# A change to a kernel

A Trainium2 kernel in Tile for eight cores. Each change is traced through the code before it is run; then its result is given, and at the end why.

## The inputs

From the reference program:

~~~python
kernel_name = 'mk_adj_resnorm_d1_adj_r2_5202cc'
~~~

The reference program's inputs, by name, type and shape, before any split over the cores:

~~~text
x: bfloat16 [128, 128, 384]
adj: bfloat16 [128, 128, 128]
L0_gnn_wq: bfloat16 [384, 384]
L0_gnn_bq: bfloat16 [384]
L0_gnn_wk: bfloat16 [384, 384]
L0_gnn_bk: bfloat16 [384]
L0_gnn_wv: bfloat16 [384, 384]
L0_gnn_bv: bfloat16 [384]
L0_gnn_wo: bfloat16 [384, 384]
L0_gnn_bo: bfloat16 [384]
L0_gnn_w1: bfloat16 [384, 1536]
L0_gnn_b1: bfloat16 [1536]
L0_gnn_w2: bfloat16 [1536, 384]
L0_gnn_b2: bfloat16 [384]
L0_gnn_alpha1: bfloat16 [384]
L0_gnn_gamma1: bfloat16 [384]
L0_gnn_alpha2: bfloat16 [384]
L0_gnn_gamma2: bfloat16 [384]
~~~

## The kernel

This version passes the check below.

~~~python
from concourse import bass, mybir
from concourse.libnrt import (
    PhysicalAddress,
    get_dma_mask_from_physical,
    logical_to_physical_core_id,
)
from concourse.masks import make_identity
BF = mybir.dt.bfloat16
F32 = mybir.dt.float32
ACTF = mybir.ActivationFunctionType
ALU = mybir.AluOpType
AX = mybir.AxisListType
ENG = mybir.EngineType
NB = 16
G = 4
NG = NB // G
NL = 2
D = 384
H = 8
DH = 48
FF = 1536
KT = 3
FT = 12
SCALE = DH**-0.5
ROOT_D = D**0.5
def input_shard_spec():
    return {}
def _phys(logical, node):
    return logical_to_physical_core_id(logical, node, trn_type="TRN2")
def kernel(tc, ins, outs):
    nc = tc.nc
    V, S, P, T = nc.vector, nc.scalar, nc.gpsimd, nc.tensor
    out = outs[0]
    w = {k[7:]: v for k, v in ins.items() if k.startswith("L0_gnn_")}
    x_in, adj_in = ins["x"], ins["adj"]
    import contextlib
    with contextlib.ExitStack() as es:
        cst = es.enter_context(tc.sbuf_pool(name="cst", bufs=1))
        big = es.enter_context(tc.sbuf_pool(name="big", bufs=2))
        wk2 = es.enter_context(tc.sbuf_pool(name="wk2", bufs=2))
        sm = es.enter_context(tc.sbuf_pool(name="sm", bufs=8))
        ps = es.enter_context(tc.psum_pool(name="ps", bufs=8))
        def bank():
            return ps.tile([128, 512], F32, name="bank")
        def half(tile):
            return tile[:].bitcast(BF)
        rx = cst.tile([128, 7, NL, D], BF, name="rx")
        dpool = es.enter_context(tc.tile_pool(name="dpool", bufs=1, space=bass.MemoryType.DRAM))
        rxd = dpool.tile([7, NB - NL, 128, D], BF, name="rxd")
        res = cst.tile([128, NB, D], BF, name="res")
        x_all = cst.tile([128, NB, D], BF, name="x_all")
        adj_all = cst.tile([128, NB, 128], BF, name="adj_all")
        ident = cst.tile([128, 128], BF, name="ident")
        pid = nc.sync.partition_id()
        def load_x(lo, hi):
            nc.sync.dma_start(out=x_all[:, lo:hi, :],
                              in_=x_in[bass.ds(pid * NB + lo, hi - lo)].rearrange("b p d -> p b d"))
        def load_adj(lo, hi):
            nc.sync.dma_start(out=adj_all[:, lo:hi, :],
                              in_=adj_in[bass.ds(pid * NB + lo, hi - lo)].rearrange("b p d -> p b d"))
        def wload(name, kt, n, eng):
            t = cst.tile([128, kt, n], BF, name=name + "_sb")
            eng.dma_start(out=t[:], in_=w[name].rearrange("(k p) n -> p k n", p=128))
            return t
        vec = cst.tile([28, 128], BF, name="vec")
        V.memset(vec[:], 0.0)
        V.memset(vec[0:1, :].rearrange("o (g c) -> o g c", c=32)[:, :, :16], 1.0)
        warm = cst.tile([128, 512], BF, name="warm")
        V.memset(warm[:], 0.0)
        wqd = wload("wq", KT, D, nc.scalar)
        for i, nme in enumerate(("bq", "bk")):
            lo = 22 + 3 * i
            nc.scalar.dma_start(out=vec[lo : lo + 2, :].rearrange("t (g c) -> t g c", c=32),
                                in_=w[nme].rearrange("(t g e) -> t g e", t=2, e=DH)[:, :, :32])
            nc.scalar.dma_start(out=vec[lo + 2 : lo + 3, :].rearrange("o (g j c) -> o g j c", j=2, c=16),
                                in_=w[nme].rearrange("(o j g e) -> o g j e", o=1, j=2, e=DH)[:, :, :, 32:])
        make_identity(nc, ident[:])
        load_x(0, 2)
        load_x(2, 4)
        wkd = wload("wk", KT, D, nc.sync)
        load_adj(0, 4)
        wv = wload("wv", KT, D, nc.sync)
        for i, nme in enumerate(("alpha1", "gamma1", "bv")):
            P.dma_start(out=vec[13 + 3 * i : 16 + 3 * i, :], in_=w[nme].rearrange("(t c) -> t c", c=128))
        P.dma_start(out=vec[1:13, :], in_=w["b1"].rearrange("(t c) -> t c", c=128))
        wo = wload("wo", KT, D, nc.sync)
        def bcast(name):
            t = cst.tile([128, D], BF, name=name + "_b")
            nc.sync.dma_start(out=t[:], in_=w[name][:].partition_broadcast(128))
            return t
        bo_b = bcast("bo")
        load_x(4, 8)
        load_adj(4, 8)
        al1_b = bcast("alpha1")
        ga1_b = bcast("gamma1")
        b2_b = bcast("b2")
        w1 = wload("w1", KT, FF, nc.sync)
        w2 = wload("w2", FT, D, nc.sync)
        al2_b = bcast("alpha2")
        ga2_b = bcast("gamma2")
        for g in range(2, NG):
            load_x(g * G, g * G + G)
            load_adj(g * G, g * G + G)
        mhalf = cst.tile([128, 1], F32, name="mhalf")
        V.memset(mhalf[:], -0.5)
        tick = cst.tile([128, 1], F32, name="tick")
        S.activation(tick[:], mhalf[:], ACTF.Exp)
        wps = bank()
        for _ in range(9):
            T.matmul(wps[:], warm[:, :128], warm[:], start=True, stop=True)
        wqp = cst.tile([128, KT, 3, 128], BF, name="wqp")
        wkp = cst.tile([128, KT, 3, 128], BF, name="wkp")
        def permute(wp, wd):
            src = wd[:].rearrange("p k (h e) -> p k h e", e=DH)
            V.tensor_copy(wp[:, :, 0:2, :].rearrange("p k t (g c) -> p k (t g) c", c=32), src[:, :, :, :32])
            dst = wp[:, :, 2, :].rearrange("p k (g j c) -> p k g j c", j=2, c=16)
            for j in range(2):
                V.tensor_copy(dst[:, :, :, j, :], src[:, :, 4 * j : 4 * j + 4, 32:])
        vtb = cst.tile([128, 28], BF, name="vtb")
        vt = cst.tile([128, 28], F32, name="vt")
        modd = cst.tile([128, 1], F32, name="modd")
        bqs = cst.tile([128, 3], F32, name="bqs")
        def consts_vt():
            tp = bank()
            T.transpose(half(tp)[:, :28], vec[:], ident[:28, :28])
            V.tensor_copy(vtb[:], half(tp)[:, :28])
            V.tensor_copy(vt[:], half(tp)[:, :28])
        def consts_qk():
            tp = bank()
            T.transpose(half(tp)[:, :28], vec[:], ident[:28, :28])
            V.tensor_copy(vt[:, 22:28], half(tp)[:, 22:28])
            V.tensor_copy(vt[:, 0:1], half(tp)[:, 0:1])
            V.tensor_scalar(out=bqs[:], in0=vt[:, 22:25], scalar1=SCALE, scalar2=None, op0=ALU.mult)
            V.tensor_scalar(out=modd[:], in0=vt[:, 0:1], scalar1=-1.0, scalar2=1.0, op0=ALU.mult, op1=ALU.add)
        bo_c = cst.tile([128, D], F32, name="bo_c")
        b1c = cst.tile([128, FT], F32, name="b1c")
        gb_b = cst.tile([128, D], BF, name="gb_b")
        al2_f = cst.tile([128, D], F32, name="al2_f")
        def consts_late():
            tp = bank()
            T.transpose(half(tp)[:, :28], vec[:], ident[:28, :28])
            V.tensor_copy(vtb[:, 1:22], half(tp)[:, 1:22])
            V.tensor_copy(vt[:, 1:22], half(tp)[:, 1:22])
            p = bank()
            for k in range(KT):
                T.matmul(p[:, :D], vtb[:, 19 + k : 20 + k].to_broadcast([128, 128]), wo[:, k, :],
                         start=k == 0, stop=k == KT - 1)
            V.tensor_add(bo_c[:], p[:, :D], bo_b[:])
            V.tensor_add(gb_b[:], ga1_b[:], b2_b[:])
        def consts_ffn():
            p2 = bank()
            for f in range(FT):
                for k in range(KT):
                    T.matmul(p2[:, f : f + 1], w1[:, k, f * 128 : (f + 1) * 128], vtb[:, 16 + k : 17 + k],
                             start=k == 0, stop=k == KT - 1)
            V.tensor_add(b1c[:], vt[:, 1:13], p2[:, :FT])
            for k in range(KT):
                V.tensor_scalar(out=w1[:, k, :], in0=w1[:, k, :], scalar1=vt[:, 13 + k : 14 + k], scalar2=None,
                                op0=ALU.mult)
            V.tensor_scalar(out=al2_f[:], in0=al2_b[:], scalar1=ROOT_D, scalar2=None, op0=ALU.mult)
        def inv_root(dst, src, eps):
            P.tensor_scalar(out=dst[:], in0=src, scalar1=eps, scalar2=None, op0=ALU.add)
            P.tensor_tensor(out=dst[:], in0=dst[:], in1=mhalf[:], op=ALU.pow)
        st = {}
        rl_all = cst.tile([128, NB, H], F32, name="rl_all")
        et_all = cst.tile([128, NB, 128], BF, name="et_all")
        vs = []
        for i in range(8):
            v = cst.tile([128, H, DH + 1], BF, name=f"v{i}")
            P.memset(v[:, :, DH : DH + 1], 1.0)
            vs.append(v)
        def stage_ax(g, k):
            d = st.setdefault(g, {})
            if k == 0:
                d["xT"] = big.tile([128, KT, 512], BF, name="xT")
                d["qT"] = big.tile([128, 3, 512], BF, name="qT")
                d["kT"] = big.tile([128, 4, 512], BF, name="kT")
                d["x1T"] = big.tile([128, KT, 512], BF, name="x1T")
            tp = bank()
            for b in range(G):
                T.transpose(half(tp)[:, b * 128 : (b + 1) * 128], x_all[:, g * G + b, k * 128 : (k + 1) * 128],
                            ident[:])
            V.tensor_copy(d["xT"][:, k, :], half(tp)[:, :512])
        def stage_aj(g):
            tp = bank()
            for b in range(G):
                T.transpose(half(tp)[:, b * 128 : (b + 1) * 128], adj_all[:, g * G + b, :], ident[:])
            S.activation(et_all[:, g * G : (g + 1) * G, :].rearrange("p b k -> p (b k)"), half(tp)[:, :512], ACTF.Exp)
        def stage_aq(g, t):
            d = st[g]
            p = bank()
            for k in range(KT):
                T.matmul(p[:], wqp[:, k, t, :], d["xT"][:, k, :], start=k == 0, stop=k == KT - 1)
            S.activation(d["qT"][:, t, :], p[:], ACTF.Identity, bias=bqs[:, t : t + 1], scale=SCALE)
        def stage_ak(g, t):
            d = st[g]
            p = bank()
            for k in range(KT):
                T.matmul(p[:], wkp[:, k, t, :], d["xT"][:, k, :], start=k == 0, stop=k == KT - 1)
            bias = vt[:, 25 + t : 26 + t]
            if t < 2:
                V.tensor_scalar(out=d["kT"][:, t, :], in0=p[:], scalar1=bias, scalar2=None, op0=ALU.add)
            else:
                V.tensor_scalar(out=d["kT"][:, 2, :], in0=p[:], scalar1=bias, scalar2=vt[:, 0:1], op0=ALU.add,
                                op1=ALU.mult)
                V.tensor_scalar(out=d["kT"][:, 3, :], in0=p[:], scalar1=bias, scalar2=modd[:], op0=ALU.add,
                                op1=ALU.mult)
        def stage_av(g, b):
            p = bank()
            for k in range(KT):
                T.matmul(p[:, :D], st[g]["xT"][:, k, b * 128 : (b + 1) * 128], wv[:, k, :], start=k == 0,
                         stop=k == KT - 1)
            S.activation(vs[(g * G + b) % 8][:, :, :DH], p[:, :D].rearrange("p (h c) -> p h c", c=DH), ACTF.Copy)
        bt = {}
        def stage_b1(i0):
            d = st[i0 // G]
            sp = [bank() for _ in range(4)]
            for b in range(2):
                cs = slice((i0 + b) % G * 128, ((i0 + b) % G + 1) * 128)
                for j in range(2):
                    for g in range(4):
                        r = slice(32 * g, 32 * g + 32)
                        o = sp[g][:, (b * 2 + j) * 128 : (b * 2 + j + 1) * 128]
                        T.matmul(o, d["kT"][r, j, cs], d["qT"][r, j, cs], start=True, stop=False,
                                 tile_position=(32 * g, 0))
                    for g in range(4):
                        r = slice(32 * g, 32 * g + 32)
                        o = sp[g][:, (b * 2 + j) * 128 : (b * 2 + j + 1) * 128]
                        T.matmul(o, d["kT"][r, 2 + j, cs], d["qT"][r, 2, cs], start=False, stop=True,
                                 tile_position=(32 * g, 0))
            pe = wk2.tile([128, 4, 2, 2, 128], BF, name="pe")
            for g in range(4):
                S.activation(pe[:, g].rearrange("p b j q -> p (b j q)"), sp[g][:], ACTF.Exp)
            for b in range(2):
                pr = wk2.tile([128, 4, 2, 128], BF, name="pr", bufs=4)
                bt[i0 + b] = {"pr": pr}
                V.tensor_tensor(out=pr[:], in0=pe[:, :, b],
                                in1=et_all[:, i0 + b, :].unsqueeze(1).unsqueeze(1).to_broadcast([128, 4, 2, 128]),
                                op=ALU.mult)
        def stage_b2a(i):
            e = bt[i]
            e["xb"] = xb = wk2.tile([128, D], F32, name="xb", bufs=4)
            P.tensor_tensor(out=xb[:], in0=x_all[:, i, :], in1=bo_c[:], op=ALU.add)
            cx = bank()
            v = vs[i % 8]
            for h in range(H):
                T.matmul(cx[:, h * 49 : (h + 1) * 49], e["pr"][:, h % 4, h // 4, :], v[:, h, :],
                         start=True, stop=True)
            c3 = cx[:, : H * 49].rearrange("p (h c) -> p h c", c=49)
            rl = rl_all[:, i, :]
            V.reciprocal(rl, c3[:, :, DH])
            e["cxn"] = cxn = wk2.tile([128, H, DH], BF, name="cxn")
            V.tensor_tensor(out=cxn[:], in0=c3[:, :, :DH], in1=rl.unsqueeze(2).to_broadcast([128, H, DH]), op=ALU.mult)
        def stage_b2b(i):
            e = bt[i]
            ct = bank()
            cf = e["cxn"][:].rearrange("p h c -> p (h c)")
            for k in range(KT):
                T.transpose(half(ct)[:, k * 128 : (k + 1) * 128], cf[:, k * 128 : (k + 1) * 128], ident[:])
            e["cT"] = cT = wk2.tile([128, D], BF, name="cT")
            V.tensor_copy(cT[:], half(ct)[:, :D])
        def stage_b3(i):
            e = bt[i]
            ao = bank()
            for k in range(KT):
                T.matmul(ao[:, :D], e["cT"][:, k * 128 : (k + 1) * 128], wo[:, k, :], start=k == 0, stop=k == KT - 1)
            r = wk2.tile([128, D], F32, name="r")
            V.tensor_tensor(out=r[:], in0=ao[:, :D], in1=e["xb"][:], op=ALU.add)
            sq = wk2.tile([128, D], BF, name="sq")
            ss = sm.tile([128, 1], F32, name="ss")
            S.activation(sq[:], r[:], ACTF.Square, accum_out=ss[:])
            rs = sm.tile([128, 1], F32, name="rs")
            inv_root(rs, ss[:], 1e-6 * D)
            e["rn"] = rn = wk2.tile([128, D], BF, name="rn")
            P.tensor_scalar(out=rn[:], in0=r[:], scalar1=rs[:], scalar2=ROOT_D, op0=ALU.mult, op1=ALU.mult)
        def stage_b4(i):
            e, d = bt.pop(i), st[i // G]
            cs = slice(i % G * 128, (i % G + 1) * 128)
            rt = bank()
            for k in range(KT):
                T.transpose(half(rt)[:, k * 128 : (k + 1) * 128], e["rn"][:, k * 128 : (k + 1) * 128], ident[:])
            V.tensor_copy(d["x1T"][:, :, cs], half(rt)[:, :D].rearrange("p (k q) -> p k q", k=KT))
            rr = wk2.tile([128, D], BF, name="rr", bufs=12)
            d["rr", i] = rr
            P.tensor_tensor(out=rr[:], in0=e["rn"][:], in1=al1_b[:], op=ALU.mult)
            P.tensor_tensor(out=rr[:], in0=rr[:], in1=gb_b[:], op=ALU.add)
        def stage_c(g, f):
            d = st[g]
            if f == 0:
                d["hT"] = big.tile([128, FT, 512], BF, name="hT")
            p = bank()
            for k in range(KT):
                T.matmul(p[:], w1[:, k, f * 128 : (f + 1) * 128], d["x1T"][:, k, :], start=k == 0, stop=k == KT - 1)
            S.activation(d["hT"][:, f, :], p[:], ACTF.Silu, bias=b1c[:, f : f + 1])
        def stage_d(i):
            d = st[i // G]
            cs = slice(i % G * 128, (i % G + 1) * 128)
            y = bank()
            for f in range(FT):
                T.matmul(y[:, :D], d["hT"][:, f, cs], w2[:, f, :], start=f == 0, stop=f == FT - 1)
            xg = wk2.tile([128, D], BF, name="xg")
            V.tensor_tensor(out=xg[:], in0=x_all[:, i, :], in1=ga2_b[:], op=ALU.add)
            s = wk2.tile([128, D], F32, name="s")
            V.tensor_tensor(out=s[:], in0=y[:, :D], in1=d["rr", i][:], op=ALU.add)
            sq = wk2.tile([128, D], BF, name="sq")
            ss = sm.tile([128, 1], F32, name="ss")
            S.activation(sq[:], s[:], ACTF.Square, accum_out=ss[:])
            rs = sm.tile([128, 1], F32, name="rs")
            inv_root(rs, ss[:], 1e-6 * D)
            z = wk2.tile([128, D], BF, name="z")
            V.scalar_tensor_tensor(out=z[:], in0=s[:], scalar=rs[:], in1=al2_f[:], op0=ALU.mult, op1=ALU.mult)
            u = wk2.tile([128, D], BF, name="u")
            V.tensor_tensor(out=u[:], in0=z[:], in1=xg[:], op=ALU.add)
            bs = sm.tile([128, 6], F32, name="bs")
            V.bn_stats(out=bs[:], in_=u[:])
            mv = sm.tile([128, 2], F32, name="mv")
            V.bn_aggr(out=mv[:], in_=bs[:])
            rs3 = sm.tile([128, 1], F32, name="rs3")
            inv_root(rs3, mv[:, 1:2], 1e-5)
            V.tensor_scalar(out=res[:, i, :], in0=u[:], scalar1=mv[:, 0:1], scalar2=rs3[:], op0=ALU.subtract,
                            op1=ALU.mult)
        chunks = [(0, 4), (4, 8), (8, 12), (12, 14), (14, 16)]
        def landing(r, lo, hi):
            if lo >= NB - NL:
                return rx[:, r, lo - NB + NL : hi - NB + NL, :]
            return rxd[r, lo:hi].rearrange("b p d -> p b d")
        def landed(lo, hi):
            return rx[:, :, lo - NB + NL : hi - NB + NL, :] if lo >= NB - NL else rxd[:, lo:hi]
        def send(cc, c):
            lo, hi = chunks[c]
            for arm in tc.SwitchCoreId([ENG.Pool], n=256):
                rank, node = arm.logical % 8, arm.node_id_4
                base = arm.logical - rank
                if rank:
                    dst = _phys(base, node)
                    pa = PhysicalAddress.from_phys(dst, node_id=node)
                    cc.remote_dma(landing(rank - 1, lo, hi), res[:, lo:hi, :], remote_sem=cc.sems[c], pid=pa.pnc,
                                  routing_id=pa.rid, dma_engine_mask=get_dma_mask_from_physical(int(arm) % 128, dst))
                else:
                    n = sum(bin(get_dma_mask_from_physical(_phys(base + r, node), int(arm) % 128)).count("1")
                            for r in range(1, 8))
                    cc.wait_entry_barrier(synchronizes=[])
                    cc.wait_inc(cc.sems[c], n, acquire=[landed(lo, hi)])
        def store(c):
            lo, hi = chunks[c]
            for arm in tc.SwitchCoreId([ENG.SP], n=256):
                if arm.logical % 8 == 0:
                    nc.sync.dma_start(out=out[lo:hi].rearrange("b p d -> p b d"), in_=res[:, lo:hi, :])
                    for r in range(1, 8):
                        nc.sync.dma_start(out=out[r * NB + lo : r * NB + hi].rearrange("b p d -> p b d"),
                                          in_=landing(r - 1, lo, hi))
        with tc.collective(replica_groups=[list(range(8))], shared_outs=[rx[:], rxd[:]], sems=len(chunks)) as cc:
            send_after = {hi - 1: c for c, (lo, hi) in enumerate(chunks)}
            def dd(i):
                if 0 <= i < NB:
                    stage_d(i)
                    if i in send_after:
                        send(cc, send_after[i])
            with contextlib.nullcontext():
                for k in range(KT):
                    stage_ax(0, k)
                permute(wqp, wqd)
                consts_qk()
                permute(wkp, wkd)
                for t in range(3):
                    stage_aq(0, t)
                    stage_ak(0, t)
                stage_aj(0)
                for b in range(G):
                    stage_av(0, b)
                A = [("x", 0), ("x", 1), ("x", 2), ("j",), ("k", 0), ("q", 0), ("k", 1), ("q", 1), ("k", 2), ("q", 2),
                     ("v", 0), ("v", 1), ("v", 2), ("v", 3)]
                fa = {"x": stage_ax, "j": stage_aj, "k": stage_ak, "q": stage_aq, "v": stage_av}
                slot_a = [2, 2, 1, 1, 1, 1, 1, 1, 1, 1, 1, 1]
                for g in range(NG + 2):
                    units = list(A) if g + 1 < NG else []
                    def next_a():
                        if units:
                            u = units.pop(0)
                            fa[u[0]](g + 1, *u[1:])
                    if g < NG:
                        stage_b1(g * G)
                    dd((g - 2) * G + 2)
                    if g < NG:
                        stage_b1(g * G + 2)
                    dd((g - 2) * G + 3)
                    if g == 0:
                        consts_late()
                    if g == 1:
                        consts_ffn()
                    for s in range(FT):
                        if 0 <= g - 1 < NG:
                            stage_c(g - 1, s)
                        if g < NG:
                            for n in range(G):
                                i, o = g * G + n, s - 2 * n
                                if o == 0:
                                    stage_b2a(i)
                                if o == 1:
                                    stage_b2b(i)
                                if o == 2:
                                    stage_b3(i)
                                if o == 5:
                                    stage_b4(i)
                        for _ in range(slot_a[s]):
                            next_a()
                    dd((g - 1) * G)
                    dd((g - 1) * G + 1)
            for c in range(len(chunks)):
                store(c)
~~~

## The check

Each version is built for the chip and then run in the instruction-level simulator with its race detector on. The run must end, and the outputs must be finite and agree with the reference within bounds. A version can fail by a data race, a semaphore race, a deadlock, NaN or inf, wrong values, a read of memory that it has not written, or a refusal by the build. The simulator fills memory that was never written with NaN and refuses most reads of bytes that still belong to an earlier tile. Tile gives a tile its slot at its first write; tiles of one tag take their slots in the order in which the code first writes them, while other ready work may be reordered; a deadlock over slots is found when the kernel is built. The race detector takes semaphore waits and drains, with what follows from them, as order. Queue order serves between TensorE's matmuls and transposes, except in the row-tile case below; on another engine it does not order a compute instruction's write after an earlier compute instruction's read, whatever the distance. It also counts as data races, when nothing orders them, two engines on one PSUM bank and 32-partition quadrant, reads included; two matmuls from different row tiles of one tiling mode into one bank and quadrant; and two Pool instructions in which different Q7 cores both read or both write the same 16 partitions, the cores being counted from each operand's start partition. A wait on an engine's compute instruction covers its earlier compute instructions. Most reads of SBUF or PSUM bytes last written under another tensor's name are refused, padding included.

## Change 1, to the kernel above

~~~diff
--- before.py
+++ after.py
@@ -80,9 +80,7 @@
         wkd = wload("wk", KT, D, nc.sync)
         load_adj(0, 4)
         wv = wload("wv", KT, D, nc.sync)
-        for i, nme in enumerate(("alpha1", "gamma1", "bv")):
-            P.dma_start(out=vec[13 + 3 * i : 16 + 3 * i, :], in_=w[nme].rearrange("(t c) -> t c", c=128))
-        P.dma_start(out=vec[1:13, :], in_=w["b1"].rearrange("(t c) -> t c", c=128))
+        nc.sync.dma_start(out=vec[19:22, :], in_=w["bv"].rearrange("(t c) -> t c", c=128))
         wo = wload("wo", KT, D, nc.sync)
         def bcast(name):
             t = cst.tile([128, D], BF, name=name + "_b")
@@ -91,16 +89,20 @@
         bo_b = bcast("bo")
         load_x(4, 8)
         load_adj(4, 8)
+        nc.sync.dma_start(out=vec[13:16, :], in_=w["alpha1"].rearrange("(t c) -> t c", c=128))
+        nc.sync.dma_start(out=vec[16:19, :], in_=w["gamma1"].rearrange("(t c) -> t c", c=128))
+        nc.sync.dma_start(out=vec[1:13, :], in_=w["b1"].rearrange("(t c) -> t c", c=128))
         al1_b = bcast("alpha1")
         ga1_b = bcast("gamma1")
         b2_b = bcast("b2")
         w1 = wload("w1", KT, FF, nc.sync)
+        load_x(8, 12)
+        load_adj(8, 12)
         w2 = wload("w2", FT, D, nc.sync)
         al2_b = bcast("alpha2")
         ga2_b = bcast("gamma2")
-        for g in range(2, NG):
-            load_x(g * G, g * G + G)
-            load_adj(g * G, g * G + G)
+        load_x(12, 16)
+        load_adj(12, 16)
         mhalf = cst.tile([128, 1], F32, name="mhalf")
         V.memset(mhalf[:], -0.5)
         tick = cst.tile([128, 1], F32, name="tick")
@@ -120,11 +122,6 @@
         vt = cst.tile([128, 28], F32, name="vt")
         modd = cst.tile([128, 1], F32, name="modd")
         bqs = cst.tile([128, 3], F32, name="bqs")
-        def consts_vt():
-            tp = bank()
-            T.transpose(half(tp)[:, :28], vec[:], ident[:28, :28])
-            V.tensor_copy(vtb[:], half(tp)[:, :28])
-            V.tensor_copy(vt[:], half(tp)[:, :28])
         def consts_qk():
             tp = bank()
             T.transpose(half(tp)[:, :28], vec[:], ident[:28, :28])
@@ -139,15 +136,18 @@
         def consts_late():
             tp = bank()
             T.transpose(half(tp)[:, :28], vec[:], ident[:28, :28])
-            V.tensor_copy(vtb[:, 1:22], half(tp)[:, 1:22])
-            V.tensor_copy(vt[:, 1:22], half(tp)[:, 1:22])
+            V.tensor_copy(vtb[:, 19:22], half(tp)[:, 19:22])
             p = bank()
             for k in range(KT):
                 T.matmul(p[:, :D], vtb[:, 19 + k : 20 + k].to_broadcast([128, 128]), wo[:, k, :],
                          start=k == 0, stop=k == KT - 1)
             V.tensor_add(bo_c[:], p[:, :D], bo_b[:])
+        def consts_ffn():
+            tp = bank()
+            T.transpose(half(tp)[:, :28], vec[:], ident[:28, :28])
+            V.tensor_copy(vtb[:, 1:19], half(tp)[:, 1:19])
+            V.tensor_copy(vt[:, 1:19], half(tp)[:, 1:19])
             V.tensor_add(gb_b[:], ga1_b[:], b2_b[:])
-        def consts_ffn():
             p2 = bank()
             for f in range(FT):
                 for k in range(KT):
@@ -280,7 +280,7 @@
             for k in range(KT):
                 T.transpose(half(rt)[:, k * 128 : (k + 1) * 128], e["rn"][:, k * 128 : (k + 1) * 128], ident[:])
             V.tensor_copy(d["x1T"][:, :, cs], half(rt)[:, :D].rearrange("p (k q) -> p k q", k=KT))
-            rr = wk2.tile([128, D], BF, name="rr", bufs=12)
+            rr = wk2.tile([128, D], BF, name="rr", bufs=14)
             d["rr", i] = rr
             P.tensor_tensor(out=rr[:], in0=e["rn"][:], in1=al1_b[:], op=ALU.mult)
             P.tensor_tensor(out=rr[:], in0=rr[:], in1=gb_b[:], op=ALU.add)
@@ -368,22 +368,20 @@
                 stage_aj(0)
                 for b in range(G):
                     stage_av(0, b)
-                A = [("x", 0), ("x", 1), ("x", 2), ("j",), ("k", 0), ("q", 0), ("k", 1), ("q", 1), ("k", 2), ("q", 2),
-                     ("v", 0), ("v", 1), ("v", 2), ("v", 3)]
                 fa = {"x": stage_ax, "j": stage_aj, "k": stage_ak, "q": stage_aq, "v": stage_av}
-                slot_a = [2, 2, 1, 1, 1, 1, 1, 1, 1, 1, 1, 1]
+                slot_a = {2: [("k", 0)], 4: [("q", 0)], 5: [("k", 1)], 7: [("q", 1)], 8: [("k", 2)], 10: [("q", 2)]}
                 for g in range(NG + 2):
-                    units = list(A) if g + 1 < NG else []
-                    def next_a():
-                        if units:
-                            u = units.pop(0)
-                            fa[u[0]](g + 1, *u[1:])
+                    def next_a(*units):
+                        if g + 1 < NG:
+                            for u in units:
+                                fa[u[0]](g + 1, *u[1:])
+                    next_a(("j",))
                     if g < NG:
                         stage_b1(g * G)
-                    dd((g - 2) * G + 2)
+                    next_a(("x", 0), ("x", 1), ("x", 2))
                     if g < NG:
                         stage_b1(g * G + 2)
-                    dd((g - 2) * G + 3)
+                    next_a(("v", 0), ("v", 1), ("v", 2), ("v", 3))
                     if g == 0:
                         consts_late()
                     if g == 1:
@@ -391,6 +389,8 @@
                     for s in range(FT):
                         if 0 <= g - 1 < NG:
                             stage_c(g - 1, s)
+                        if s % 3 == 0:
+                            dd((g - 2) * G + s // 3)
                         if g < NG:
                             for n in range(G):
                                 i, o = g * G + n, s - 2 * n
@@ -400,11 +400,8 @@
                                     stage_b2b(i)
                                 if o == 2:
                                     stage_b3(i)
-                                if o == 5:
+                                if o == 4:
                                     stage_b4(i)
-                        for _ in range(slot_a[s]):
-                            next_a()
-                    dd((g - 1) * G)
-                    dd((g - 1) * G + 1)
+                        next_a(*slot_a.get(s, []))
             for c in range(len(chunks)):
                 store(c)
~~~

### Trace

1. The diff, hunk by hunk.
- Hunk 1: the four Pool DMAs into `vec[13:22]` and `vec[1:13]` go; `bv` into `vec[19:22]` moves to the sync queue.
- Hunk 2: `alpha1` to `vec[13:16]`, `gamma1` to `vec[16:19]`, `b1` to `vec[1:13]`, all on sync; the loads of `x_all`/`adj_all` 8..12 move before `w2`, and 12..16 stay last.
- Hunk 3: the unused `consts_vt` goes.
- Hunk 4: `consts_late` copies only `vtb[:, 19:22]`; the header `def consts_ffn():` moves up, so a new transpose, the copies of columns 1:19 and the add into `gb_b` fall under `consts_ffn`.
- Hunk 5: tag `rr` goes from 12 to 14 slots.
- Hunk 6: the A units are placed at fixed points: `j` before the first `stage_b1`, `x` between the two, `v` after the second, `k`/`q` in the slots.
- Hunks 7 and 8: `dd` moves to s = 0, 3, 6, 9 with base `(g - 2) * G`; `stage_b4` runs at o == 4; the two `dd` calls at the end of the loop go.

2. `vec` rows. The old loop put i=0 at 13:16, i=1 at 16:19, i=2 at 19:22, so the row numbers agree. Each source is 384 values as 3 by 128, and `b1` is 12 by 128. Does `consts_qk` see all rows? Its transpose reads `vec[:]` whole, and every DMA into `vec` is written in the code before it, so Tile's tracked dependency makes it wait. The move to sync involves no cast (bf16 to bf16: `vec` is BF, and the list of inputs gives the sources as bfloat16). Closed.

3. Columns of `vt` and `vtb`. Readers of `vt`: `vt[:, 0:1]` and `vt[:, 22:28]`, written by `consts_qk`; `vt[:, 1:13]` and `vt[:, 13 + k : 14 + k]`, in `consts_ffn` after its new copy of 1:19. Readers of `vtb`: `19 + k` in `consts_late`, after the copy of 19:22; `16 + k` in `consts_ffn`, after 1:19. `vt[:, 19:22]` is no longer written and has no reader. Closed.

4. `gb_b`. The text after the change reads: `V.tensor_add(bo_c[:], p[:, :D], bo_b[:])` ends `consts_late`; then `def consts_ffn():`, the transpose, two copies, and `V.tensor_add(gb_b[:], ga1_b[:], b2_b[:])`. That is the sole write of `gb_b`. The call sites are unchanged: `if g == 0: consts_late()` and `if g == 1: consts_ffn()`.
Who reads it? `stage_b4`: `P.tensor_tensor(out=rr[:], in0=rr[:], in1=gb_b[:], op=ALU.add)`. When does the first read come? In loop g = 0, `if g < NG` holds, and o = s - 2n equals 4 at s = 4 for n = 0, at 6 for n = 1, at 8 for n = 2, at 10 for n = 3. So `stage_b4(0)` to `stage_b4(3)` are all traced in g = 0. `consts_ffn` is traced only at g = 1, after both `stage_b1` calls of that trip.
Could the later write be scheduled ahead of the read? Tile tracks dependencies in the traced order: a write after a read is a WAR edge, so the add into `gb_b` must follow the four reads. Nothing else writes those bytes under that name: `cst` has one slot for the name and no memset touches it. Before the change the add stood in `consts_late`, before the slot loop of g = 0, which is why it was safe. Followed to a fault: four Pool reads of an unwritten tile.

5. `bo_c`, the neighbouring constant. It is read by `stage_b2a(0)` at s = 0 of g = 0; `consts_late` precedes the slot loop at g = 0. Written first. Closed.

6. `w1`, `b1c`, `al2_f`. `stage_c(0, s)` first runs at g = 1, after `consts_ffn`; `stage_d(0)` runs at g = 2. Closed.

7. `dd` coverage. g = 2 gives i = 0..3, g = 3 gives 4..7, g = 4 gives 8..11, g = 5 gives 12..15; g = 0 and 1 give negative i and are skipped. Sends follow i = 3, 7, 11, 13, 15, one per chunk, in the old order. `hT` for group g-2 was completed in the previous trip. In trip g, `hT(g-1)` and `hT(g-2)` are both live, which is 2 slots. `hT(g)` comes in trip g+1, after the last reader of `hT(g-2)`. Closed.

8. `rr` slots. Group g's tiles are written in trip g and read in trip g+2 at s = 0, 3, 6, 9. In trip 2, 8 tiles are live at s = 0; one is freed at 0, one at 3, one is written at 4, one freed then one written at 6, one written at 8, one freed at 9, one written at 10. The peak is 8, under 14. Growth is 2 x 768 = 1536 bytes a partition. A rough sum: about 93 KB in `cst`, 51,200 in `big`, about 50,200 in `wk2`, and 1 to 2 KB in `sm`, near 196,000 of about 212,992 usable bytes. Closed.

9. Moved A units. `stage_aj(g+1)` writes `et_all` of group g+1 while `stage_b1(g)` reads group g; disjoint columns. `stage_ax(g+1, 0)` makes new `xT`, `qT`, `kT`, `x1T`; with two slots each displaces group g-1. `xT(g-1)` was last read in trip g-2, `qT`/`kT(g-1)` in trip g-1. `x1T(g-1)` is read by `stage_c(g-1, s)` through trip g, but `x1T(g+1)` is first written by `stage_b4` in trip g+1, and the slot is given at the first write. `stage_av(g+1, b)` writes `vs[(4(g+1) + b) % 8]`, the half of group g-1, whose `stage_b2a` reads ended in trip g-1. `next_a(("k", 0))` at s = 2 follows all three `x`. Closed.

10. `stage_b4` at o == 4. `rn(i)` is made at o == 2, two slots earlier. At s = 2n + 4 the inner loop takes n first, so `stage_b4(i)` precedes `stage_b3(i+1)`; two `rn` slots suffice. `bt.pop(i)` still follows the last use of `bt[i]`. No deadlock arises from this tag.

11. Weighing. Step 4 stands on every schedule: the first read of `gb_b` in g = 0 precedes its only write in g = 1. NaN from unwritten bytes would otherwise travel through `rr` into `s`, but the read itself is the earlier event. Because a tile gets its slot at its first write, the builder might instead meet a tile with no slot, or a reader and writer waiting on each other; the printed lines do not settle that. The forecast is a read of memory never written, with the build's own complaint as the lesser possibility.

Verdict before the run: it reads memory that it has not written, or goes out of bounds (chance of passing: 2 in 100).

### Result

The version read memory that it had not written, or went out of bounds.

~~~text
concourse.bass_interp.WorkerFailure: Worker process crashed during simulation: 1 (exit code 1), 2 (exit code 1), 3 (exit code 1), 4 (exit code 1), 5 (exit code 1), 6 (exit code 1), 7 (exit code 1), 8 (exit code 1)
Worker 1 raised RuntimeError: Attempt to read data for sbuf tensor gb_b_191 (id: 35) accessed memory that's uninitialized
(The other workers' errors are in this exception's `raised`, and on stderr.)
~~~

## Trying a fix

Step 4 found it: the message's `gb_b_191` is the tile that `stage_b4` reads in trip 0 and `consts_ffn` first writes in trip 1. The sum must be written in `consts_late`, already called before trip 0's slots. The other constants are written before their readers.

~~~diff
--- before.py
+++ after.py
@@ -143,4 +143,5 @@
                          start=k == 0, stop=k == KT - 1)
             V.tensor_add(bo_c[:], p[:, :D], bo_b[:])
+            V.tensor_add(gb_b[:], ga1_b[:], b2_b[:])
         def consts_ffn():
             tp = bank()
@@ -148,5 +149,4 @@
             V.tensor_copy(vtb[:, 1:19], half(tp)[:, 1:19])
             V.tensor_copy(vt[:, 1:19], half(tp)[:, 1:19])
-            V.tensor_add(gb_b[:], ga1_b[:], b2_b[:])
             p2 = bank()
             for f in range(FT):
~~~

The sole write of `gb_b` now precedes all sixteen `stage_b4` calls, and both of its inputs are loaded before it in the code. No tile or slot is added. The remaining risk is a fault that the early stop hid, in the moved units or the delayed `stage_d`. The slot orders of `rr`, `hT`, `x1T`, `rn` and `vs` hold on a recount, and each chunk is still sent after its last block, so a pass is likely. Chance of passing: 93 in 100.

The patched version passed the check.

The run confirms that with the `gb_b` add back in `consts_late` the whole check passes; the patched version was not run on a chip. The patch cures the fault: the write now precedes every read. The two hunks were tested only together. It gives up the deferral of this one add to `consts_ffn`. Any traced point before `stage_b4(0)` in trip 0 would also serve.

## Why change 1 failed

The deciding rule is in the check: a version can fail by a read of memory that it has not written, and the four Pool reads of `gb_b` are such reads. The order comes from the code. Tile follows the order in which accesses are written there, so an add traced after the four reads cannot supply them. Before the change its place in `consts_late`, called ahead of the slot loop of g = 0, protected those lines.

A chip would be harmed too (not run): the first four blocks of `rr` would add whatever SBUF held instead of `gamma1` plus `b2`.

The trace in hindsight. Step 4 decided the case, and its recount holds. The result settles the doubt left open in step 11, whether the builder would object first: it did not, and the simulator refused the read. The patched version passed with the moved units, the delayed `stage_d` and the 14 slots of `rr` in place, so no second fault showed.

To carry over. When a change moves a `def` line or splits constant set-up between functions, list each tile whose write changed function and check that its new call is traced before its first reader: compare their loop trips, and within one trip their order.
